# A change to a kernel

A Trainium2 kernel in raw Bass. Each change is traced through the code before it is run; then its result is given, and at the end why.

## The inputs

From the reference program:

~~~python
kernel_name = 'mk_vit_tower_d1_tok_img4096_r4_5c1ca8'
~~~

The reference program's inputs, by name, type and shape:

~~~text
x: float32 [64, 128, 64, 2]
L0_tok_log_dt: float32 [128, 2]
L0_tok_Lambda: float32 [64, 2]
L0_attn_Wq: float32 [1024, 1024]
L0_attn_Wk: float32 [1024, 256]
L0_attn_Wv: float32 [1024, 256]
L0_attn_Wo: float32 [1024, 1024]
L0_ffn_A: float32 [8, 16, 1024]
L0_ffn_B: float32 [8, 1024, 16]
L0_ffn_Wr: float32 [8, 1024]
L0_ffn_br: float32 [8]
~~~

## The kernel

This version passes the check below. Parts that the changes do not touch are left out, as marked.

~~~python
from contextlib import ExitStack
import concourse.bass as bass
import numpy as np
from concourse import mybir
f32 = mybir.dt.float32
f16 = mybir.dt.float16
ALU = mybir.AluOpType
ACT = mybir.ActivationFunctionType
AX = mybir.AxisListType
P = 128
NB = 64
T = 128
D = 1024
NS = 64
H, G, HD = 32, 8, 32
HG = H // G
# ... lines 17 to 19 left out
WS = 64.0
INV_WS = 1.0 / WS
LN_EPS = 1e-5
RECIP_EPS = 1e-7
SEG = 32
HALF = D // 2
DIG = HALF // SEG
# ... lines 27 to 32 stand in the diff
QUAD = PAIRS // 2
ZR = 4
SUMMED = (2, 3, 7)
MAGIC = 12582912.0
INV_2PI = 0.15915494309189535
TWO_PI_HI = 6.28125
TWO_PI_LO = 2.0 * float(np.pi) - 6.28125
PI_SAFE = 3.1415925
C_IDENT, C_MASK = 0, 128
# ... lines 42 to 44 left out
def constants():
# ... lines 46 to 48 left out
    inv_freq = (1.0 / np.float32(ROPE_BASE) ** (np.arange(0, HD, 2, dtype=np.float32) / HD)).astype(np.float32)
    freqs = np.arange(T, dtype=np.float32)[:, None] * inv_freq[None]
    cos, sin = np.cos(freqs).astype(np.float64), np.sin(freqs).astype(np.float64)
    for at_c, at_s, s in ((C_QC, C_QS, -INV_WS / np.sqrt(HD)), (C_KC, C_KS, INV_WS)):
        c[:, at_c:at_c + HD] = np.concatenate([cos, cos], 1) * s
        c[:, at_s:at_s + HD] = np.concatenate([-sin, sin], 1) * s
# ... lines 55 to 64 left out
def vit_layer(nc, x, log_dt, lam, wq, wk, wv, wo, fa, fb, wr, br, consts, h0, out):
    with ExitStack() as keep:
        def sbk(name, shape, dt=f32):
            return keep.enter_context(nc.sbuf_tensor(name, shape, dt))
        W = {
            "cst": sbk("cst", [P, C_N]),
            "ident16": sbk("ident16", [P, P], f16),
            "br_all": sbk("br_all", [P, NF]),
            "wq_hi": sbk("wq_hi", [P, KC, D], f16), "wq_lo": sbk("wq_lo", [P, KC, D], f16),
            "wo_hi": sbk("wo_hi", [P, KC, D], f16), "wo_lo": sbk("wo_lo", [P, KC, D], f16),
            "wkv_hi": sbk("wkv_hi", [P, KC, 512], f16), "wkv_lo": sbk("wkv_lo", [P, KC, 512], f16),
            "aw_hi": sbk("aw_hi", [P, KC, AW], f16), "aw_lo": sbk("aw_lo", [P, KC, AW], f16),
            "bm_hi": sbk("bm_hi", [P, D], f16), "bm_lo": sbk("bm_lo", [P, D], f16),
        }
        s4_stage(nc, x, log_dt, lam, wq, wk, wv, wo, fa, fb, wr, br, consts, h0, W)
        layer_stage(nc, h0, out, W)
V_Z, V_X, V_F, N_PRE = 8, 14, 19, 54
def s4_stage(nc, x, log_dt, lam, wq, wk, wv, wo, fa, fb, wr, br, consts, h0, W):
    with ExitStack() as ctx:
        def sb(name, shape, dt=f32):
            return ctx.enter_context(nc.sbuf_tensor(name, shape, dt))
        def sem(name):
            return ctx.enter_context(nc.semaphore(name))
        cst = W["cst"]
        ident = cst[:, C_IDENT:C_IDENT + P]
# ... lines 90 to 130 left out
        hps = [[ctx.enter_context(nc.psum_tensor(f"hps{i}{j}", [P, 512], f32)) for j in range(2)] for i in range(2)]
        xps = [[ctx.enter_context(nc.psum_tensor(f"xps{i}{j}", [P, 512], f32)) for j in range(2)] for i in range(2)]
# ... lines 133 to 158 left out
        h_v = h0.rearrange("c (j s) l -> s c j l", s=2)
# ... lines 160 to 170 left out
        def table(eng, k, j, s, ring):
            return eng.tensor_tensor(
# ... lines 173 to 175 left out
        with nc.Block() as block:
            @block.sync
            def _(sp):
                sp.dma_start(ldt, log_dt.rearrange("t r -> (t r)").partition_broadcast(P)).then_inc(small_in, 16)
                for r in range(2):
                    sp.dma_start(lam_p[r * NS:(r + 1) * NS, :], lam).then_inc(small_in, 16)
                sp.dma_start(cst[:, :], consts).then_inc(small_in, 16)
                sp.dma_start(W["br_all"][:, :], br.partition_broadcast(P)).then_inc(small_in, 16)
                for i in range(2):
                    sp.sem_inc(h_sent[i], 32)
                def load_x(k):
                    for s in range(2):
                        sp.dma_start(xq[64 * s:64 * s + 64, :, :],
                                     x_v[s, :, bass.ds(k * PAIRS, PAIRS), :]).then_inc(x_in, 16)
                def chunk(cc, h, last):
                    k = 2 * cc + h
                    if not last:
                        sp.wait_ge(xd_done, k + 1)
# ... lines 194 to 196 left out
                    for j in range(PAIRS):
                        if j in (0, 2, 4):
                            n = j // 2
                            sp.wait_ge(w_lo, 3 * k + n + 1)
                            ring = (3 * h + n) % 2
                            for at, src in srcs[n]:
                                sp.dma_start(wst[ring][:, at:at + src.shape[1]],
                                             src[rows_, :]).then_inc(w_in[ring], 16)
                        pair = k * PAIRS + j
                        sp.wait_ge(h_copied, 2 * pair + 6)
                        for s in range(2):
                            sp.dma_start(h_v[s, :, bass.ds(pair, 1), :].rearrange("c j l -> c (j l)"),
                                         hout[j % 2][64 * s:64 * s + 64, :]).then_inc(h_sent[j % 2], 16)
                load_x(0)
                sp.dma_start(fa_st[:, :], fa.rearrange("h r d -> (h r) d")).then_inc(ffn_in, 16)
                sp.dma_start(wr_st[:, :], wr).then_inc(ffn_in, 16)
                for h in range(NF):
                    sp.dma_start(fb_st[:, :, h * R:(h + 1) * R],
                                 fb[h].rearrange("(k p) r -> p k r", p=P)).then_inc(ffn_in, 16)
                with sp.Fori(0, CHUNKS // 2 - 1) as cc:
# ... lines 217 to 220 left out
                for i in range(2):
                    sp.wait_ge(h_sent[i], 32 * (T // 4) + 32)
            @block.gpsimd
            def _(pool):
                pool.sem_inc(z_p, 1)
# ... lines 226 to 236 left out
                def digits_i(k, ring):
# ... lines 238 to 243 left out
                    nc.gpsimd.tensor_tensor(u[ring][:, 1, :, :], m3[:, :, :], m4[:, :, :],
                                            ALU.subtract).then_inc(tab_p, 1)
# ... lines 246 to 271 left out
                for n in range(5):
                    pool.wait_ge(ffn_hi, n + 1)
                    hi, _, scaled = ffn_parts(n, "hi")
                    lo = ffn_parts(n, "lo")[0]
                    nc.gpsimd.tensor_tensor(lo, scaled, hi, ALU.subtract).then_inc(ffn_lo, 1)
                pool.wait_ge(pre_v, N_PRE)
                digits_i(0, 0)
                with pool.Fori(0, CHUNKS // 2 - 1) as cc:
# ... lines 280 to 284 left out
            def _(act):
                act.sem_inc(h_copied, 4)
# ... lines 287 to 295 left out
                def split_x(k, ring, first):
# ... lines 297 to 300 left out
                    for n in range(3):
                        last = nc.scalar.activation(xd[ring][:, :, n, :], parts[:, :, :, n % 2], ACT.Copy)
                    last.then_inc(xd_done, 1)
                def weight_hi(cc, h, n):
# ... lines 305 to 307 left out
                    nc.scalar.activation(W[name + "_hi"][:, bass.ds(k, 1), :].rearrange("p k n -> p (k n)"),
                                         wst[ring][:, 0:width], ACT.Copy, scale=WS).then_inc(w_hi, 1)
                def chunk(cc, h, last):
                    k = 2 * cc + h
                    for j in range(PAIRS):
# ... lines 313 to 322 left out
                        for n in range(2):
                            nc.scalar.activation(hout[j % 2][:, n * HALF:(n + 1) * HALF], hps[j % 2][n][:, :],
                                                 ACT.Copy).then_inc(h_copied, 1)
# ... lines 326 to 336 left out
                for n in range(5):
                    act.wait_ge(ffn_t, n + 1)
                    dst, src, scaled = ffn_parts(n, "hi")
                    nc.scalar.activation(dst, src, ACT.Copy, scale=WS)
                    nc.scalar.activation(scaled, src, ACT.Copy, scale=WS).then_inc(ffn_hi, 1)
                with act.Fori(0, CHUNKS // 2 - 1) as cc:
# ... lines 343 to 347 left out
            def _(dve):
# ... lines 349 to 355 left out
                def angles_a(k):
# ... lines 357 to 363 left out
                    V.tensor_scalar(turns[:, :, :], turns[:, :, :], MAGIC, None, ALU.subtract).then_inc(tab_v, 1)
# ... lines 365 to 406 left out
                def weight_lo(k, h, n):
# ... lines 408 to 410 left out
                    hi, lo = (W[name + s][:, bass.ds(k, 1), :].rearrange("p k n -> p (k n)") for s in ("_hi", "_lo"))
                    V.scalar_tensor_tensor(lo, wst[ring][:, 0:width], WS, hi, ALU.mult, ALU.subtract).then_inc(w_lo, 1)
# ... lines 413 to 437 left out
                dve.sem_inc(z_v, 1)
                dve.sem_inc(w_lo, 2)
                dve.sem_inc(xw_v, 4)
# ... lines 441 to 459 left out
                step(V.tensor_scalar(pk, pk, MAGIC, None, ALU.subtract))
# ... lines 461 to 484 left out
                step(V.scalar_tensor_tensor(dr, nd_r[:, 1, :], lam_p[:, 0:1], t0, ALU.mult, ALU.subtract),
# ... lines 486 to 495 left out
                step(V.tensor_tensor(gr, gr, q0, ALU.mult),
                     V.tensor_tensor(gi, t0, t1, ALU.subtract))
                step(V.tensor_tensor(gi, gi, q0, ALU.mult),
                     V.tensor_scalar(t1, gr, im_row, None, ALU.mult))
                step(V.tensor_scalar(t0, gi, im_row, None, ALU.mult),
                     V.scalar_tensor_tensor(ss[:, :], gi, neg_re_row, t1, ALU.mult, ALU.subtract))
                step(V.scalar_tensor_tensor(rr[:, :], gr, re_row, t0, ALU.mult, ALU.subtract))
# ... lines 503 to 506 left out
                V.tensor_copy(W["ident16"][:, :], ident)
                dve.wait_ge(ffn_lo, 5)
                with dve.Fori(0, CHUNKS // 2 - 1) as cc:
# ... lines 510 to 514 left out
            def _(pe):
                def transposes(k, h, q, ring):
                    pe.wait_ge(xd_done, k + 1)
                    pe.wait_ge(xw_v, 2 * q + 1)
                    for swap in range(2):
                        for j in range(QUAD):
                            parts = xd[h][:, QUAD * ring + j, swap:swap + 2, :].rearrange("p r n -> p (r n)")
                            last = pe.transpose(xps[ring][swap][:, j * P:(j + 1) * P], parts, ident)
# ... lines 523 to 546 left out
                pe.sem_inc(z_used, ZR)
                pe.wait_ge(small_in, 80)
                pe.wait_ge(ffn_in, 16 * (2 + NF))
                for n in range(5):
                    for k in range(KC if n == 2 else 4):
                        if n == 2:
                            last = pe.transpose(fps[n][:, k * NF:(k + 1) * NF], wr_st[:, k * P:(k + 1) * P],
                                                ident[0:NF, 0:NF])
                        elif n < 2:
                            at = (4 * n + k) * P
                            last = pe.transpose(fps[n][:, k * P:(k + 1) * P], fa_st[:, at:at + P], ident)
                        else:
                            last = pe.transpose(fps[n][:, k * P:(k + 1) * P], fb_st[:, 4 * (n - 3) + k, :], ident)
# ... lines 560 to 562 left out
                with pe.Fori(0, CHUNKS // 2 - 1) as cc:
# ... lines 564 to 567 left out
def layer_stage(nc, h0, out, W):
    with ExitStack() as ctx:
        def sb(name, shape, dt=f32):
            return ctx.enter_context(nc.sbuf_tensor(name, shape, dt))
        def sem(name):
            return ctx.enter_context(nc.semaphore(name))
        cst, ident16 = W["cst"], W["ident16"]
        ident = cst[:, C_IDENT:C_IDENT + P]
        mask = cst[:, C_MASK:C_MASK + P]
        h_ln = sb("h_ln", [P, D])
        h_res = sb("h_res", [P, D])
        xn = [sb(f"xn{i}", [P, D]) for i in range(2)]
        xt_hi = [sb(f"xt_hi{i}", [P, KC, P], f16) for i in range(2)]
        xt_lo = [sb(f"xt_lo{i}", [P, KC, P], f16) for i in range(2)]
        bn = [sb(f"bn{i}", [P, 12]) for i in range(2)]
        mv = [sb(f"mv{i}", [P, 2]) for i in range(2)]
        nrm = [sb(f"nrm{i}", [P, 8]) for i in range(2)]
        rt_c = sb("rt_c", [P, 512])
        rt_s = sb("rt_s", [P, 512])
        qr = sb("qr", [P, 512])
        qs = sb("qs", [P, H, 2, 2, HD], f16)
        kt_c = sb("kt_c", [P, G * HD])
        kt_s = sb("kt_s", [P, G * HD])
# ... lines 591 to 598 stand in the diff
        smin = [sb(f"smin{i}", [P, HG]) for i in range(2)]
# ... lines 600 to 607 stand in the diff
        z8 = sb("z8", [P, NF])
        e8 = sb("e8", [P, NF])
        w8 = sb("w8", [P, NF])
        s8 = sb("s8", [P, 4])
        ls = sb("ls", [P, P])
        ls_hi = sb("ls_hi", [P, P], f16)
# ... lines 614 to 620 stand in the diff
        pc = ctx.enter_context(nc.psum_tensor("pc", [P, 512], f32))
        tq = ctx.enter_context(nc.psum_tensor("tq", [P, 1024], f16))
        tx = ctx.enter_context(nc.psum_tensor("tx", [P, 512], f32))
        tx16 = tx[:, :].bitcast(f16)
        ln_in = sem("ln_in")
        res_in = sem("res_in")
# ... lines 627 to 633 stand in the diff
        wo_done = sem("wo_done")
        ctx_used = sem("ctx_used")
        low_done = sem("low_done")
        out_done = sem("out_done")
        xt_done = [sem(f"xt_done{i}") for i in range(2)]
        kt_done = sem("kt_done")
        lst_done = sem("lst_done")
# ... lines 641 to 647 stand in the diff
        xth_done = [sem(f"xth_done{i}") for i in range(2)]
        low_e = sem("low_e")
        lsh_done = sem("lsh_done")
        qh_done = sem("qh_done")
        kh_done = sem("kh_done")
        vh_done = sem("vh_done")
# ... lines 654 to 660 stand in the diff
        kv_used = sem("kv_used")
        q_used = sem("q_used")
        h1_done = sem("h1_done")
        h2_done = sem("h2_done")
        low_v = sem("low_v")
        lsl_done = sem("lsl_done")
        qd_done = sem("qd_done")
# ... lines 668 to 672 left out
        vl_done = sem("vl_done")
        p_norm = sem("p_norm")
        FIRST, LAST = 3, NB - 3
        def has(b):
            return not isinstance(b, int) or 0 <= b < NB
        def reached(eng, s, per, b, k=0):
            if isinstance(b, int):
                if b < 0 or per * b + k == 0:
                    return
                if b >= NB:
                    b, k = NB, 0
# ... lines 684 to 689 stand in the diff
            for m, (s, per, ahead, k) in enumerate(tiles):
                if isinstance(i, int) or m == (n - 1) % len(tiles):
                    reached(pe, s, per, i + ahead - (m >= n), k)
        def wo_free(eng, b, g):
            if g < KC - 1:
                reached(eng, ctx_used, KC - 1, b - 1, g + 1)
            else:
                reached(eng, wo_done, 2, b)
        PA = ((kv_used, 1, 1, 1), (h1_done, 2, -1, 1), (q_used, 2, 1, 2))
        PB = ((h2_done, 2, -2, 1), (h1_done, 2, -1, 2), (low_v, 5, -1, 5))
        PC = ((h2_done, 2, -2, 2), (q_used, 2, 1, 1))
        TX = ((xtl_done[0], 2, 1, 2), (lsl_done, 1, -2, 1), (kt_copied, 2, 1, 1), (xtl_done[1], 2, -1, 1),
# ... lines 702 to 727 stand in the diff
            @block.tensor
            def _(pe):
                def products(ps, x_hi, x_lo, name, cols, k0, k1):
                    w_hi, w_lo = W[name + "_hi"], W[name + "_lo"]
                    for k in range(k0, k1):
                        pe.matmul(ps, x_hi[:, k, :], w_hi[:, k, cols], start=(k == 0), stop=False)
# ... lines 734 to 736 left out
                def scores(i, s):
# ... lines 738 to 743 left out
                    for j in range(HG):
# ... lines 745 to 747 left out
                def q_transpose(b, g):
                    if not has(b):
                        return
                    reached(pe, qd_done, 2, b, 1 + g // (G // 2))
                    reached(pe, qt_copied, G, b, g)
                    for j in range(HG):
                        last = pe.transpose(tq[:, j * P:(j + 1) * P],
# ... lines 755 to 778 stand in the diff
                        return
                    reached(pe, ln_x[w], 1, b, 1)
                    bank_free(pe, i, TX, n)
                    for j in range(4):
                        at = (4 * tile + j) * P
                        last = pe.transpose(tx[:, j * P:(j + 1) * P], xn[w][:, at:at + P], ident)
# ... lines 785 to 842 left out
                    last = products(pb[:, 0:AW], xt_hi[1], xt_lo[1], "aw", slice(0, AW), k0, k1)
                    if k1 == KC:
                        last.then_inc(low_done, 1)
                def ls_transpose(i):
                    if not has(i - 2):
                        return
# ... lines 849 to 855 stand in the diff
                            wo_half(i, 0, 0, 2)
                        if s == 3:
                            wo_half(i, 1, 2, 3)
                        if s == 6:
                            q_half(i, 0, 6, 8)
                        if s == 7:
                            x_transpose(1, i - 1, 1, i, 4)
                        q_transpose(*group(i, s + 1))
                        if s == 2:
                            wo_half(i, 0, 2, 3)
                        if s == 4:
                            wo_half(i, 1, 4, 6)
                        if s == 5:
# ... lines 869 to 875 stand in the diff
                        if s == 1:
                            kv(i, 5, 6)
                            ls_transpose(i)
                            kv(i, 6, 8)
                        if s == 2:
                            wo_half(i, 0, 3, 4)
# ... lines 882 to 885 left out
                            q_half(i, 0, 0, 1)
                            wo_half(i, 0, 7, 8)
                        if s == 5:
                            q_half(i, 0, 3, 4)
                        if s == 6:
                            q_half(i, 1, 2, 3)
# ... lines 892 to 898 stand in the diff
                            out_half(i, 0)
                            out_half(i, 1)
                        if s == 2:
                            wo_half(i, 1, 1, 2)
                        if s == 3:
                            wo_half(i, 1, 3, 4)
# ... lines 905 to 916 left out
                bodies(pe, body)
            @block.scalar
            def _(act):
                A = nc.scalar
                def copy_qt(b, g):
                    if not has(b):
                        return
                    reached(act, qt_done, G, b, g + 1)
                    pb_, pg = group(b, g - 2)
                    reached(act, s_done, G, pb_, pg + 1)
                    A.activation(qt[g % 2][:, :], tq[:, 0:HG * P], ACT.Copy).then_inc(qt_copied, 1)
                def exps(b, g):
# ... lines 929 to 946 stand in the diff
                    reached(act, pv_done, G, b, g + 1)
                    wo_free(act, b, g)
                    A.activation(ctx_hi[:, g, :], pv_ps[:, 0:P], ACT.Copy).then_inc(ctxh_done, 1)
                def norm_root(w, b):
                    if not has(b):
                        return
                    reached(act, ln_v[w], 8, b, 4)
                    A.activation(nrm[w][:, 1:2], nrm[w][:, 0:1], ACT.Ln).then_inc(ln_y[w], 1)
                    reached(act, ln_y[w], 2, b, 1)
                    A.activation(nrm[w][:, 2:3], nrm[w][:, 1:2], ACT.Exp, scale=-0.5).then_inc(ln_y[w], 1)
                def norm_apply(w, b):
# ... lines 958 to 961 left out
                    A.activation(xn[w][:, :], (h_ln, h1)[w][:, :], ACT.Identity, bias=nrm[w][:, 6:7],
                                 scale=nrm[w][:, 5:6]).then_inc(ln_x[w], 1)
                def xt_high(w, b, tile):
# ... lines 965 to 967 left out
                    A.activation(xt_hi[w][:, 4 * tile:4 * tile + 4, :],
                                 tx[:, :].rearrange("p (k t) -> p k t", k=4), ACT.Copy).then_inc(xth_done[w], 1)
                def copy_kt_a(b):
# ... lines 971 to 973 left out
                    A.activation(kt[:, 0:4, :], tx16[:, 0:4 * P].rearrange("p (k t) -> p k t", k=4),
                                 ACT.Copy).then_inc(kt_copied, 1)
                def q_high_b(b):
# ... lines 977 to 980 left out
                    A.activation(qs[:, 16:32, 0, 0, :], qr[:, :].rearrange("p (h d) -> p h d", d=HD),
                                 ACT.Copy).then_inc(qh_done, 1)
                def k_high(b):
                    if not has(b):
                        return
                    reached(act, k_sum, 1, b, 1)
# ... lines 987 to 998 stand in the diff
                    reached(act, low_v, 5, b, 2)
                    A.activation(e8[:, :], z8[:, :], ACT.Exp, bias=s8[:, 0:1],
                                 accum_out=s8[:, 1:2]).then_inc(low_e, 1)
                def ls_high(b):
                    if not has(b):
                        return
# ... lines 1005 to 1026 stand in the diff
                        if s == 5:
                            norm_root(1, i - 1)
                            norm_apply(0, i + 2)
                            norm_apply(1, i - 1)
                            copy_kt_a(i + 1)
                        if s == 6:
                            xt_high(1, i - 1, 1)
                        if s == 7:
                            xt_high(0, i + 2, 0)
                A.preload_act_table_set("natural_log_exp_and_others")
                bodies(act, body)
            @block.vector
            def _(dve):
                V = nc.vector
                def mask_min(b, g):
# ... lines 1042 to 1044 left out
                    pb_, pg = group(b, g - 2)
                    reached(dve, exp_done, G, pb_, pg + 1)
                    hold_waits(dve)
                    for j in range(HG):
                        V.tensor_tensor_reduce(sm[g % 2][:, j * P:(j + 1) * P], s_ps[:, j * P:(j + 1) * P],
                                               mask, 1.0, 3e38, ALU.add, ALU.min,
                                               smin[g % 2][:, j:j + 1]).then_inc(masked, 1)
                def reciprocals(b, g):
                    if not has(b):
# ... lines 1054 to 1064 stand in the diff
                    reached(dve, ctxh_done, G, b, g + 1)
                    V.tensor_tensor(ctx_lo[:, g, :], pv_ps[:, 0:P], ctx_hi[:, g, :], ALU.subtract).then_inc(ctxl_done, 1)
                def norm_half(w, src, b, half):
                    V.bn_stats(bn[w][:, 6 * half:6 * half + 6], src[:, 512 * half:512 * half + 512]).then_inc(ln_v[w], 1)
                def norm_stats(w, b):
                    reached(dve, ln_v[w], 8, b, 2)
                    hold_waits(dve)
# ... lines 1072 to 1086 left out
                def norm1_stats(b):
                    if not has(b):
                        return
                    dve.wait_ge(ln_in, 16 * b + 16)
                    norm_half(0, h_ln, b, 0)
                    norm_half(0, h_ln, b, 1)
                    norm_stats(0, b)
                def xt_low(w, b, tile):
# ... lines 1095 to 1097 left out
                    V.tensor_tensor(xt_lo[w][:, 4 * tile:4 * tile + 4, :], tx[:, :].rearrange("p (k t) -> p k t", k=4),
                                    xt_hi[w][:, 4 * tile:4 * tile + 4, :], ALU.subtract).then_inc(xtl_done[w], 1)
                def rotate(cos_part, sin_part, src, n, at_c, at_s):
                    x4 = src.rearrange("p (h a d) -> p h a d", h=n, a=2)
                    c = cst[:, at_c:at_c + HD].unsqueeze(1).broadcast_to([P, n, HD])
                    V.tensor_tensor(cos_part.rearrange("p (h d) -> p h d", d=HD),
                                    src.rearrange("p (h d) -> p h d", d=HD), c, ALU.mult)
                    y4 = sin_part.rearrange("p (h a d) -> p h a d", h=n, a=2)
                    for a in range(2):
                        sn = cst[:, at_s + a * HD // 2:at_s + (a + 1) * HD // 2]
                        last = V.tensor_tensor(y4[:, :, a, :], x4[:, :, 1 - a, :],
                                               sn.unsqueeze(1).broadcast_to([P, n, HD // 2]), ALU.mult)
                    return last
                def kv_rotate(b):
# ... lines 1112 to 1114 left out
                    reached(dve, vl_done, 1, b)
                    reached(dve, k_sum, 1, b)
                    V.tensor_scalar(vf[:, :], pa[:, G * HD:], INV_WS, None, ALU.mult)
                    rotate(kt_c[:, :], kt_s[:, :], pa[:, 0:G * HD], G, C_KC, C_KS).then_inc(kv_used, 1)
# ... lines 1119 to 1124 left out
                def q_high_a(b):
# ... lines 1126 to 1129 left out
                    V.tensor_copy(qs[:, 0:16, 0, 0, :], qr[:, :].rearrange("p (h d) -> p h d", d=HD)).then_inc(qh_done, 1)
# ... lines 1131 to 1150 left out
                def residual1(b, half):
# ... lines 1152 to 1154 left out
                    dve.wait_ge(res_in, 16 * b + 16)
                    cols = slice(512 * half, 512 * half + 512)
                    V.scalar_tensor_tensor(h1[:, cols], (pa, pb)[half][:, :], INV_WS, h_res[:, cols],
                                           ALU.mult, ALU.add).then_inc(h1_done, 1)
                    reached(dve, h1_done, 2, b, half + 1)
# ... lines 1160 to 1162 left out
                def residual2(b, half):
# ... lines 1164 to 1166 left out
                    if half == 0:
                        reached(dve, out_sent, 16, b)
                    cols = slice(512 * half, 512 * half + 512)
                    V.scalar_tensor_tensor(h2[:, cols], (pb, pc)[half][:, :], INV_WS, h1[:, cols],
                                           ALU.mult, ALU.add).then_inc(h2_done, 1)
# ... lines 1172 to 1185 left out
                    V.tensor_scalar(w8[:, :], e8[:, :], s8[:, 2:3], FFN_SCALE * INV_WS, ALU.mult, ALU.mult).then_inc(low_v, 1)
                    reached(dve, low_v, 5, b, 4)
                    V.tensor_tensor(ls[:, :].rearrange("p (h r) -> p h r", r=R),
                                    pb[:, 0:P].rearrange("p (h r) -> p h r", r=R),
                                    w8[:, :].unsqueeze(2).broadcast_to([P, NF, R]), ALU.mult).then_inc(low_v, 1)
                def ls_low(b):
                    if not has(b):
# ... lines 1193 to 1199 stand in the diff
                        mask_min(i, s)
                        if s == 0:
                            xt_low(0, i + 1, 1)
                        if s == 1:
                            ls_low(i - 2)
                            kv_rotate(i + 1)
                            residual2(i - 2, 0)
                            q_double(i, 1)
                        if s == 2:
                            norm1_stats(i + 2)
                        if s == 4:
                            norm_refine(0, i + 2)
                            k_double(i + 1)
                        if s == 5:
                            residual1(i - 1, 1)
                        if s == 6:
                            q_rotate(i + 1, 0)
                            q_high_a(i + 1)
                        if s == 7:
                            xt_low(1, i - 1, 1)
                            copy_kt_b(i + 1)
                            q_rotate(i + 1, 1)
                        reciprocals(i, s)
                        if s == 1:
# ... lines 1224 to 1233 stand in the diff
                            residual1(i - 1, 0)
                        if s == 6:
                            q_double(i + 1, 0)
                        if s == 7:
                            xt_low(0, i + 2, 0)
                bodies(dve, body)
            @block.gpsimd
            def _(pool):
                def normalise(b, g):
# ... lines 1243 to 1245 left out
                    p3 = pr[g % 2][:, :].rearrange("p (j k) -> p j k", j=HG)
                    nc.gpsimd.tensor_tensor(p3, p3, rinv[g % 2][:, :].unsqueeze(2).broadcast_to([P, HG, P]),
                                            ALU.mult).then_inc(p_norm, 1)
                def sum_q(b, half):
# ... lines 1250 to 1252 left out
                    pb_, ph = (b, 0) if half else (b - 1, 1)
                    reached(pool, qh_done, 2, pb_, ph + 1)
                    reached(pool, ql_done, 2, pb_, ph + 1)
                    nc.gpsimd.tensor_tensor(qr[:, :], rt_c[:, :], rt_s[:, :], ALU.add).then_inc(q_sum, 1)
                def q_low(b, half):
# ... lines 1258 to 1261 left out
                    nc.gpsimd.tensor_tensor(part[:, :, 1, :], qr[:, :].rearrange("p (h d) -> p h d", d=HD),
                                            part[:, :, 0, :], ALU.subtract).then_inc(ql_done, 1)
# ... lines 1264 to 1267 left out
                    reached(pool, kh_done, 1, b)
                    reached(pool, kl_done, 1, b)
                    nc.gpsimd.tensor_tensor(kr[:, :], kt_c[:, :], kt_s[:, :], ALU.add).then_inc(k_sum, 1)
                def k_low(b):
                    if not has(b):
                        return
# ... lines 1274 to 1294 stand in the diff
                            sum_q(i + 1, 0)
                            q_low(i + 1, 0)
                bodies(pool, body)
_INS = ['x', 'L0_tok_log_dt', 'L0_tok_Lambda', 'L0_attn_Wq', 'L0_attn_Wk', 'L0_attn_Wv', 'L0_attn_Wo',
        'L0_ffn_A', 'L0_ffn_B', 'L0_ffn_Wr', 'L0_ffn_br']
def kernel(**inputs):
# ... lines 1301 to 1309 left out
    h0 = nc.dram_tensor("h0", (NB, T, D), f32).ap()
    out = nc.dram_tensor("out", (NB, T, D), f32, kind="ExternalOutput").ap()
    x, log_dt, lam, wq, wk, wv, wo, fa, fb, wr, br, consts = args
    vit_layer(nc, x, log_dt, lam, wq, wk, wv, wo, fa, fb, wr, br, consts, h0, out)
    r = run_bass_kernel_spmd(nc, [arrays], core_ids=[0])
    return r.results[0]["out"]
~~~

## The check

Each version is built for the chip and then run in the instruction-level simulator with its race detector on. The run must end, and the outputs must be finite and agree with the reference within bounds. A version can fail by a data race, a semaphore race, a deadlock, NaN or inf, wrong values, a read of memory that it has not written, or a refusal by the build. The simulator fills memory that was never written with NaN and refuses most reads of bytes that still belong to an earlier tile.

## Change 1, to the kernel above

~~~diff
--- before.py
+++ after.py
@@ -27,6 +27,7 @@
 NPOS = DIG + SEG
 FFN_SCALE = 2.0 * NF
 ROPE_BASE = 500000.0
+RP = 4
 TC = 16
 CHUNKS = T // TC
 PAIRS = TC // 2
@@ -591,8 +592,8 @@
         kr = sb("kr", [P, G * HD])
         ks = sb("ks", [P, G, 2, 2, HD], f16)
         vf = sb("vf", [P, G * HD])
-        v_hi = sb("v_hi", [P, G * HD], f16)
-        v_lo = sb("v_lo", [P, G * HD], f16)
+        v_hi = [sb(f"v_hi{i}", [P, G * HD], f16) for i in range(2)]
+        v_lo = [sb(f"v_lo{i}", [P, G * HD], f16) for i in range(2)]
         qt = [sb(f"qt{i}", [P, HG * P], f16) for i in range(2)]
         kt = sb("kt", [P, G, P], f16)
         sm = [sb(f"sm{i}", [P, HG * P]) for i in range(2)]
@@ -600,8 +601,8 @@
         pr = [sb(f"pr{i}", [P, HG * P]) for i in range(2)]
         rsum = [sb(f"rsum{i}", [P, HG]) for i in range(2)]
         rinv = [sb(f"rinv{i}", [P, HG]) for i in range(2)]
-        pt_hi = sb("pt_hi", [P, HG * P], f16)
-        pt_lo = sb("pt_lo", [P, HG * P], f16)
+        p16 = [sb(f"p16{i}", [P, 2 * HG * P], f16) for i in range(2)]
+        pt = [sb(f"pt{i}", [P, 2 * HG, P], f16) for i in range(RP)]
         ctx_hi = sb("ctx_hi", [P, G, P], f16)
         ctx_lo = sb("ctx_lo", [P, G, P], f16)
         h1 = sb("h1", [P, D])
@@ -614,7 +615,6 @@
         ls_lo = sb("ls_lo", [P, P], f16)
         h2 = sb("h2", [P, D])
         s_ps = ctx.enter_context(nc.psum_tensor("s_ps", [P, 512], f32))
-        pt_ps = ctx.enter_context(nc.psum_tensor("pt_ps", [P, 512], f32))
         pv_ps = ctx.enter_context(nc.psum_tensor("pv_ps", [P, 512], f32))
         pa = ctx.enter_context(nc.psum_tensor("pa", [P, 512], f32))
         pb = ctx.enter_context(nc.psum_tensor("pb", [P, 512], f32))
@@ -627,7 +627,8 @@
         out_sent = sem("out_sent")
         s_done = sem("s_done")
         qt_done = sem("qt_done")
-        pt_done = sem("pt_done")
+        pt_in = [sem(f"pt_in{i}") for i in range(RP)]
+        sp_held = sem("sp_held")
         pv_done = sem("pv_done")
         kv_done = sem("kv_done")
         q_done = sem("q_done")
@@ -641,7 +642,7 @@
         qt_copied = sem("qt_copied")
         kt_copied = sem("kt_copied")
         exp_done = sem("exp_done")
-        pth_done = sem("pth_done")
+        ph_done = sem("ph_done")
         ctxh_done = sem("ctxh_done")
         ln_y = [sem(f"ln_y{i}") for i in range(2)]
         ln_x = [sem(f"ln_x{i}") for i in range(2)]
@@ -654,7 +655,7 @@
         waits_held = sem("waits_held")
         masked = sem("masked")
         rinv_done = sem("rinv_done")
-        ptl_done = sem("ptl_done")
+        pl_done = sem("pl_done")
         ctxl_done = sem("ctxl_done")
         ln_v = [sem(f"ln_v{i}") for i in range(2)]
         xtl_done = [sem(f"xtl_done{i}") for i in range(2)]
@@ -684,6 +685,8 @@
             eng.wait_ge(s, per * b + k)
         def hold_waits(dve):
             dve.sem_inc(waits_held, 1)
+        def landed(eng, b, g):
+            reached(eng, pt_in[g % RP], 16 * (G // RP), b, 16 * (g // RP + 1))
         def group(i, s):
             return (i - 1, s + G) if s < 0 else (i + 1, s - G) if s >= G else (i, s)
         def bank_free(pe, i, tiles, n):
@@ -702,26 +705,41 @@
               (xtl_done[1], 2, -1, 2), (kt_copied, 2, 1, 2), (xtl_done[0], 2, 2, 1))
         def bodies(eng, body):
             for i in range(-2, FIRST):
-                body(i)
-            with eng.Fori(FIRST, LAST) as i:
-                body(i)
+                body(i, i % 2)
+            with eng.Fori(0, (LAST - FIRST) // 2) as c:
+                body(2 * c + FIRST, FIRST % 2)
+                body(2 * c + (FIRST + 1), (FIRST + 1) % 2)
             for i in range(LAST, NB + 2):
-                body(i)
+                body(i, i % 2)
         with nc.Block() as block:
             @block.sync
             def _(sp):
                 def row(ap, b):
                     return ap[bass.ds(b, 1), :, :].rearrange("b t d -> (b t) d")
-                def body(i):
-                    if has(i - 1):
-                        reached(sp, h1_done, 2, i - 1)
-                        sp.dma_start(h_res[:, :], row(h0, i - 1)).then_inc(res_in, 16)
-                    if has(i - 2):
-                        reached(sp, h2_done, 2, i - 2, 2)
-                        sp.dma_start(row(out, i - 2), h2[:, :]).then_inc(out_sent, 16)
-                    if has(i + 3):
-                        reached(sp, ln_x[0], 1, i + 2, 1)
-                        sp.dma_start(h_ln[:, :], row(h0, i + 3)).then_inc(ln_in, 16)
+                def p_transpose(b, g):
+                    if not has(b):
+                        return
+                    reached(sp, pl_done, G, b, g + 1)
+                    sp.sem_inc(sp_held, 1)
+                    pb_, pg = group(b, g - RP)
+                    reached(sp, pv_done, G, pb_, pg + 1)
+                    sp.sem_inc(sp_held, 1)
+                    sp.dma_start_transpose(pt[g % RP][:, :, :], p16[g % 2][:, :]).then_inc(pt_in[g % RP], 16)
+                def body(i, odd):
+                    for s in range(G):
+                        if s == 0 and has(i - 1):
+                            reached(sp, h1_done, 2, i - 1)
+                            sp.sem_inc(sp_held, 1)
+                            sp.dma_start(h_res[:, :], row(h0, i - 1)).then_inc(res_in, 16)
+                        if s == 2 and has(i - 2):
+                            reached(sp, h2_done, 2, i - 2, 2)
+                            sp.sem_inc(sp_held, 1)
+                            sp.dma_start(row(out, i - 2), h2[:, :]).then_inc(out_sent, 16)
+                        if s == 6 and has(i + 3):
+                            reached(sp, ln_x[0], 1, i + 2, 1)
+                            sp.sem_inc(sp_held, 1)
+                            sp.dma_start(h_ln[:, :], row(h0, i + 3)).then_inc(ln_in, 16)
+                        p_transpose(*group(i, s - 1))
                 sp.dma_start(h_ln[:, :], row(h0, 0)).then_inc(ln_in, 16)
                 bodies(sp, body)
                 sp.wait_ge(out_sent, 16 * NB)
@@ -755,24 +773,16 @@
                                             qs[:, HG * g + j, :, :, :].rearrange("p a b d -> p (a b d)"),
                                             ident16[:, :])
                     last.then_inc(qt_done, 1)
-                def p_transpose(b, g):
-                    if not has(b):
-                        return
-                    reached(pe, p_norm, G, b, g + 1)
-                    reached(pe, ptl_done, G, b, g)
-                    for j in range(HG):
-                        last = pe.transpose(pt_ps[:, j * P:(j + 1) * P], pr[g % 2][:, j * P:(j + 1) * P], ident)
-                    last.then_inc(pt_done, 1)
-                def values(b, g):
-                    if not has(b):
-                        return
-                    reached(pe, ptl_done, G, b, g + 1)
+                def values(b, g, odd):
+                    if not has(b):
+                        return
+                    landed(pe, b, g)
                     reached(pe, vl_done, 1, b, 1)
                     reached(pe, ctxl_done, G, b, g)
-                    for n, (v, pt) in enumerate(((v_hi, pt_hi), (v_lo, pt_hi), (v_hi, pt_lo))):
+                    for n, (v, lo) in enumerate(((v_hi[odd], 0), (v_lo[odd], 0), (v_hi[odd], HG))):
                         for j in range(HG):
                             last = pe.matmul(pv_ps[j * HD:(j + 1) * HD, 0:P], v[:, g * HD:(g + 1) * HD],
-                                             pt[:, j * P:(j + 1) * P], start=(n == 0), stop=(n == 2))
+                                             pt[g % RP][:, lo + j, :], start=(n == 0), stop=(n == 2))
                     last.then_inc(pv_done, 1)
                 def x_transpose(w, b, tile, i, n):
                     if not has(b):
@@ -849,7 +859,7 @@
                     reached(pe, low_v, 5, i - 2, 5)
                     bank_free(pe, i, TX, 1)
                     pe.transpose(tx[:, 0:P], ls[:, :], ident).then_inc(lst_done, 1)
-                def body(i):
+                def body(i, odd):
                     for s in range(G):
                         scores(i, s)
                         if s == 2:
@@ -869,7 +879,7 @@
                             q_half(i, 0, 1, 3)
                         if s == 6:
                             q_half(i, 1, 0, 2)
-                        values(*group(i, s - 2))
+                        values(*group(i, s - 3), (odd - (s < 3)) % 2)
                         if s == 0:
                             x_transpose(0, i + 1, 1, i, 0)
                             kv(i, 0, 2)
@@ -892,7 +902,6 @@
                         if s == 7:
                             q_half(i, 1, 6, 8)
                             k_transpose(i + 1, 1, i, 5)
-                        p_transpose(*group(i, s - 1))
                         if s == 0:
                             kv(i, 2, 5)
                         if s == 1:
@@ -929,18 +938,20 @@
                     if not has(b):
                         return
                     pb_, pg = group(b, g - 2)
-                    reached(act, pt_done, G, pb_, pg + 1)
+                    reached(act, pl_done, G, pb_, pg + 1)
                     for j in range(HG):
                         reached(act, masked, 4 * G, b, 4 * g + j + 1)
                         last = A.activation(pr[g % 2][:, j * P:(j + 1) * P], sm[g % 2][:, j * P:(j + 1) * P], ACT.Exp,
                                             bias=smin[g % 2][:, j:j + 1], scale=-1.0,
                                             accum_out=rsum[g % 2][:, j:j + 1])
                     last.then_inc(exp_done, 1)
-                def pt_high(b, g):
-                    if not has(b):
-                        return
-                    reached(act, pt_done, G, b, g + 1)
-                    A.activation(pt_hi[:, :], pt_ps[:, :], ACT.Copy).then_inc(pth_done, 1)
+                def p_high(b, g):
+                    if not has(b):
+                        return
+                    reached(act, p_norm, G, b, g + 1)
+                    pb_, pg = group(b, g - 2)
+                    landed(act, pb_, pg)
+                    A.activation(p16[g % 2][:, 0:HG * P], pr[g % 2][:, :], ACT.Copy).then_inc(ph_done, 1)
                 def ctx_high(b, g):
                     if not has(b):
                         return
@@ -987,12 +998,12 @@
                     reached(act, kt_done, 2, b)
                     A.activation(ks[:, :, 0, 0, :], kr[:, :].rearrange("p (h d) -> p h d", d=HD),
                                  ACT.Copy).then_inc(kh_done, 1)
-                def v_high(b):
+                def v_high(b, odd):
                     if not has(b):
                         return
                     reached(act, kv_used, 1, b, 1)
-                    reached(act, pv_done, G, b)
-                    A.activation(v_hi[:, :], vf[:, :], ACT.Copy).then_inc(vh_done, 1)
+                    reached(act, pv_done, G, b - 1)
+                    A.activation(v_hi[odd][:, :], vf[:, :], ACT.Copy).then_inc(vh_done, 1)
                 def router_exp(b):
                     if not has(b):
                         return
@@ -1005,22 +1016,23 @@
                     reached(act, lst_done, 1, b, 1)
                     reached(act, out_done, 2, b)
                     A.activation(ls_hi[:, :], tx[:, 0:P], ACT.Copy).then_inc(lsh_done, 1)
-                def body(i):
+                def body(i, odd):
                     for s in range(G):
                         copy_qt(*group(i, s + 1))
                         if s == 0:
                             xt_high(0, i + 1, 1)
                         if s == 1:
                             ls_high(i - 2)
-                            v_high(i)
+                        if s == 2:
+                            v_high(i + 1, 1 - odd)
                         if s == 4:
                             k_high(i + 1)
                             norm_root(0, i + 2)
                         exps(i, s)
-                        ctx_high(*group(i, s - 2))
+                        ctx_high(*group(i, s - 3))
                         if s == 6:
                             xt_high(1, i - 1, 0)
-                        pt_high(*group(i, s - 1))
+                        p_high(*group(i, s - 1))
                         if s == 0:
                             q_high_b(i)
                             router_exp(i - 2)
@@ -1054,11 +1066,12 @@
                         return
                     reached(dve, exp_done, G, b, g + 1)
                     V.reciprocal(rinv[g % 2][:, :], rsum[g % 2][:, :]).then_inc(rinv_done, 1)
-                def pt_low(b, g):
-                    if not has(b):
-                        return
-                    reached(dve, pth_done, G, b, g + 1)
-                    V.tensor_tensor(pt_lo[:, :], pt_ps[:, :], pt_hi[:, :], ALU.subtract).then_inc(ptl_done, 1)
+                def p_low(b, g):
+                    if not has(b):
+                        return
+                    reached(dve, ph_done, G, b, g + 1)
+                    V.tensor_tensor(p16[g % 2][:, HG * P:], pr[g % 2][:, :], p16[g % 2][:, 0:HG * P],
+                                    ALU.subtract).then_inc(pl_done, 1)
                 def ctx_low(b, g):
                     if not has(b):
                         return
@@ -1193,7 +1206,7 @@
                         return
                     reached(dve, lsh_done, 1, b, 1)
                     V.tensor_tensor(ls_lo[:, :], tx[:, 0:P], ls_hi[:, :], ALU.subtract).then_inc(lsl_done, 1)
-                def body(i):
+                def body(i, odd):
                     for s in range(G):
                         if s == 0:
                             router_max(i - 2)
@@ -1224,10 +1237,10 @@
                             residual2(i - 2, 1)
                         if s == 5:
                             norm_refine(1, i - 1)
-                        ctx_low(*group(i, s - 2))
+                        ctx_low(*group(i, s - 3))
                         if s == 6:
                             xt_low(1, i - 1, 0)
-                        pt_low(*group(i, s - 1))
+                        p_low(*group(i, s - 1))
                         if s == 0:
                             router_weights(i - 2)
                         if s == 4:
@@ -1274,21 +1287,21 @@
                     reached(pool, kh_done, 1, b, 1)
                     nc.gpsimd.tensor_tensor(ks[:, :, 1, 0, :], kr[:, :].rearrange("p (h d) -> p h d", d=HD),
                                             ks[:, :, 0, 0, :], ALU.subtract).then_inc(kl_done, 1)
-                def v_low(b):
+                def v_low(b, odd):
                     if not has(b):
                         return
                     reached(pool, vh_done, 1, b, 1)
-                    nc.gpsimd.tensor_tensor(v_lo[:, :], vf[:, :], v_hi[:, :], ALU.subtract).then_inc(vl_done, 1)
-                def body(i):
+                    nc.gpsimd.tensor_tensor(v_lo[odd][:, :], vf[:, :], v_hi[odd][:, :], ALU.subtract).then_inc(vl_done, 1)
+                def body(i, odd):
                     for s in range(G):
                         if s == 0:
                             sum_q(i, 1)
                         normalise(i, s)
                         if s == 0:
-                            v_low(i)
                             q_low(i, 1)
                         if s == 2:
                             sum_k(i + 1)
+                            v_low(i + 1, 1 - odd)
                         if s == 3:
                             k_low(i + 1)
                         if s == 5:
~~~

### Trace

1. The hunks, in order.
 - `RP = 4` is added.
 - `v_hi`/`v_lo` become pairs. `pt_hi`/`pt_lo` become `p16` (2 slots, [P,1024] f16) and `pt` (4 slots, [P,8,P] f16).
 - Bank `pt_ps` goes. Semaphores become `pt_in[4]`, `sp_held`, `ph_done`, `pl_done`.
 - `landed` is new. `bodies` unrolls by two and passes a parity.
 - Sync issues eight transposing DMAs per body, with three plain DMAs at s=0, 2, 6.
 - PE loses `p_transpose`; `values` moves from s-2 to s-3.
 - ACT: `exps` waits `pl_done`, `p_high` writes p16, and `v_high` moves to block i+1 at s=2.
 - DVE: `p_low` and `ctx_low` change. Pool: `v_low` moves to i+1 at s=2.

2. Loop coverage. Fori(0, (61-3)//2) gives c=0..28: c=0 runs 3 and 4, c=14 runs 31 and 32, c=28 runs 59 and 60. Python bodies run -2..2 and 61..65. The passed parities are 1 then 0, equal to i%2, and -2%2=0, -1%2=1. All five engines' `body` accept two arguments. Coverage closes.

3. Does parity follow the block? At s<3, `values(*group(i, s - 3), (odd - (s < 3)) % 2)` handles block i-1 with flipped parity. `v_high(i + 1, 1 - odd)` writes block i+1's slot. Block 0 is written in body -1 (odd=1, slot 0) and read in body 0 at s=3 with slot 0. Block 63 is written in body 62, slot 1; its group 7 is read in body 64 at s=2 with (0-1)%2=1. Matches.

4. `pt_in` values. 16*(8//4)=32 per block. Group 0 waits pt_in[0]>=32b+16 and group 4 waits 32b+32; group 7 waits pt_in[3]>=32b+32. Can two transposes share one semaphore in flight? The second waits `pv_done` for group g-4, and PE's `values` for g-4 waited `landed`. ACT's wait for g-2 precedes `pl_done` of g, hence precedes the transpose of g+2 that next increments that semaphore. The Trainium skill wants one semaphore per in-flight slot and the full 16; both hold.

5. Is p16 overwritten while a DMA reads it? `p_high(b,g)` runs `landed(act, pb_, pg)` for g-2, the last user of slot g%2. For b=0, g=0 the block is -1 and no wait is needed. `p_low` waits `ph_done` before its half, and sync waits `pl_done` g+1 before the DMA, so both halves are written before the read.

6. Is `pt[g%4]` overwritten under a matmul? The wait on `pv_done` 8*pb+pg+1 for g-4 covers it; the increment sits on the last matmul, and the skill says matmuls complete in program order. Closed.

7. `pr`, `rsum`, `rinv`. The old `pt_done` wait protected pr from PE; readers are now p_high and p_low. `exps(g)` waits `pl_done` of g-2, behind `ph_done` of g-2, behind `p_norm` of g-2, behind `rinv_done`. The chain covers sm/rsum/rinv reuse as well.

8. `v_hi`/`v_lo`/`vf`. `v_high(b)` waits `pv_done` >= 8(b-1), all groups through block b-2, the last user of the slot. `v_low` follows `vh_done` b+1. `kv_rotate` still waits `reached(dve, vl_done, 1, b)`, so vf of b-1 has been read. `values(b)` waits `vl_done` b+1. No gap.

9. Deadlock through sync's single queue? At s=2 it waits `h2_done` 2(i-2)+2. `residual2(i - 2, 1)` sits under `if s == 1` on DVE, after `reciprocals(i,1)`, and `out_half` is at PE s=1. `exps(i,1)` needs `p_low(i-1,7)` at DVE s=0, then `p_high(i-1,7)`, then the landing of (i-1,5), issued at sync body i-1 s=6. None needs sync s=2 of body i.

10. Sync s=6 waits `ln_x[0]` of i+2, from ACT s=5. That ACT step first needs `pl_done` (i,3), `pv_done` (i,2) and the landing of (i,2), issued at sync s=3. `norm_root(1, i-1)` needs residual1's second half at DVE s=5; the printed feeders on PE lie at s=5 or before. No cycle appears. At body -2, ln_x of block 0 comes from the initial h_ln load.

11. ACT s=2 `v_high(i+1)` waits for `values(i-1,7)` on PE s=2. That needs the transpose of (i-1,7), issued at sync s=0, and `ctx_low(i-1,6)` at DVE s=1; PE's scores(i,2) needs ACT s=1. Pool's `v_low` at s=2 follows `normalise(i,2)`. No loop there.

12. `wo_half(i,0,0,2)` stands before values(i-1,7) on PE s=2. If it waited for all eight context groups, it would hang. Its waits are left out; the printed `wo_free` releases context chunk by chunk, and printed k=7 for half 0 follows values at s=2. The printed lines show no cycle.

13. ctx reuse: `ctx_high(i,0)` now at s=3 waits ctx_used 7(i-1)+1; this is later than before, hence easier. pv_ps is single, guarded by `ctxl_done` b,g before each `values`.

14. Plain DMAs. h_res load i-1 waits h1_done 2(i-1); h_out at s=2 precedes the next body's `residual2(...,0)` wait of 16b. `sp_held` has no waiter, so its increments cannot race. The final wait 16*NB is kept.

15. Transposing DMA legality. Source and destination are f16 SBUF, 128 partitions, issued from sync: HWDGE, one transposing stream, as the Trainium skill's DMA page demands. It also asks for 32-byte alignment; addresses come from the allocator, unseen, with 8- and 16-byte rows declared earlier. pt[:, lo+j, :] is the transpose of p16 columns 128(lo+j), so hi is 0..3 and lo 4..7, as `values` uses them. Values are hi*hi + lo_v*hi + hi_v*lo, the same three products.

16. Space. The layer adds 1 KiB (v) + 4 + 8 - 2 = 11 KiB; large tensors come to roughly 170 KiB, far below 208. PSUM falls to 7 banks.

17. Weighing. No fault found is certain. The riskiest new access is the DMA's read of p16 against the next `p_high`, closed by `landed(act, pb_, pg)`. Residual risks are the hidden `wo_half` waits and the transpose's alignment. The forecast is a pass.

Verdict before the run: it passes the check (chance of passing: 77 in 100).

### Result

The version passed the check. It also gave the right result on a Trainium2 chip.

## Why change 1 passed

A near version deadlocked:

~~~text
DeadlockException: Deadlock detected!
simulate(): machine quiescent with 10 timeline(s) still parked — deadlock:
  Core 0: PL waits for ACT, ACT waits for PE, PE waits for DVE, DVE waits for PL.
  The program has branches, so an instruction said to be still to come may never run.
  Core 0: PL is stuck at I-9101 (TensorTensor, kernel.py:1288): vh_done (Sem161) is 1 and must be >= 2. ACT I-6328 (Activation, kernel.py:1001) would add 1, but ACT is stuck at it; 5 more instructions would add to it.
[cut]
~~~

From that version to this one (the hunks that bear on the fault; 7 others are left out):

~~~diff
--- before.py
+++ after.py
@@ -593,6 +593,6 @@
         ks = sb("ks", [P, G, 2, 2, HD], f16)
         vf = sb("vf", [P, G * HD])
-        v_hi = sb("v_hi", [P, G * HD], f16)
-        v_lo = sb("v_lo", [P, G * HD], f16)
+        v_hi = [sb(f"v_hi{i}", [P, G * HD], f16) for i in range(2)]
+        v_lo = [sb(f"v_lo{i}", [P, G * HD], f16) for i in range(2)]
         qt = [sb(f"qt{i}", [P, HG * P], f16) for i in range(2)]
         kt = sb("kt", [P, G, P], f16)
@@ -875,5 +880,5 @@
                         if s == 6:
                             q_half(i, 1, 0, 2)
-                        values(*group(i, s - 3))
+                        values(*group(i, s - 3), (odd - (s < 3)) % 2)
                         if s == 0:
                             x_transpose(0, i + 1, 1, i, 0)
@@ -994,10 +999,10 @@
                     A.activation(ks[:, :, 0, 0, :], kr[:, :].rearrange("p (h d) -> p h d", d=HD),
                                  ACT.Copy).then_inc(kh_done, 1)
-                def v_high(b):
+                def v_high(b, odd):
                     if not has(b):
                         return
                     reached(act, kv_used, 1, b, 1)
-                    reached(act, pv_done, G, b)
-                    A.activation(v_hi[:, :], vf[:, :], ACT.Copy).then_inc(vh_done, 1)
+                    reached(act, pv_done, G, b - 1)
+                    A.activation(v_hi[odd][:, :], vf[:, :], ACT.Copy).then_inc(vh_done, 1)
                 def router_exp(b):
                     if not has(b):
@@ -1012,5 +1017,5 @@
                     reached(act, out_done, 2, b)
                     A.activation(ls_hi[:, :], tx[:, 0:P], ACT.Copy).then_inc(lsh_done, 1)
-                def body(i):
+                def body(i, odd):
                     for s in range(G):
                         copy_qt(*group(i, s + 1))
@@ -1201,5 +1207,5 @@
                     reached(dve, lsh_done, 1, b, 1)
                     V.tensor_tensor(ls_lo[:, :], tx[:, 0:P], ls_hi[:, :], ALU.subtract).then_inc(lsl_done, 1)
-                def body(i):
+                def body(i, odd):
                     for s in range(G):
                         if s == 0:
@@ -1282,10 +1288,10 @@
                     nc.gpsimd.tensor_tensor(ks[:, :, 1, 0, :], kr[:, :].rearrange("p (h d) -> p h d", d=HD),
                                             ks[:, :, 0, 0, :], ALU.subtract).then_inc(kl_done, 1)
-                def v_low(b):
+                def v_low(b, odd):
                     if not has(b):
                         return
                     reached(pool, vh_done, 1, b, 1)
-                    nc.gpsimd.tensor_tensor(v_lo[:, :], vf[:, :], v_hi[:, :], ALU.subtract).then_inc(vl_done, 1)
-                def body(i):
+                    nc.gpsimd.tensor_tensor(v_lo[odd][:, :], vf[:, :], v_hi[odd][:, :], ALU.subtract).then_inc(vl_done, 1)
+                def body(i, odd):
                     for s in range(G):
                         if s == 0:
~~~

The riskiest place is the value split. `values` now runs at `group(i, s - 3)`, so the last group of block i-1 is multiplied at PE s=2 of body i.

The near version's `reached(act, pv_done, G, b)` in `v_high` needed that very group. Its call is in a hunk left out; it was most likely still `v_high(i)` at s=1, as in the kernel before change 1. The message has Pool at the `v_low` instruction with `vh_done` 1 and needing 2, so block 1, and ACT stuck at `v_high`. ACT waits for PE: `pv_done` must reach 8. The message does not name the other two waits. DVE on Pool is likely `reached(dve, vl_done, 1, b)` in `kv_rotate(i + 1)`. PE on DVE is likely a bank or context wait. The first entry of `PA` is `kv_used`, which only that `kv_rotate` raises, and `ctx_low` of group 6 of block 0 comes later in DVE s=1. A score wait is unlikely, since `mask_min(i, 1)` stands before `kv_rotate`.

Here the changed wait cuts the ring. `v_hi` and `v_lo` are pairs, so `reached(act, pv_done, G, b - 1)` is enough to protect the slot. The slack it gives lets `v_high(i + 1, 1 - odd)` at s=2 and Pool's `v_low(i + 1, 1 - odd)` produce a block one body ahead; with the old wait that earlier position would hang as well. `kv_rotate(i + 1)` then needs `v_low(i)`, done in body i-1. The group awaited at ACT s=2 needs `ctx_low` of group 6, whose `ctx_high` is already past at ACT s=1. The rule, that a queue stuck at a wait issues nothing behind it, is seen in the code and message.

The trace in hindsight. The forecast was right. Steps 8 and 11 decided it: `v_high` waits for 8(b-1), the groups through block b-2, and PE s=2 can reach the last group without ACT s=2. One sentence of step 7 is loose, without effect on the verdict: the wait of `exps(g)` on `pl_done` does not itself order the reuse of `sm`. DVE's `mask_min` rewrites `sm`, and its own wait `reached(dve, exp_done, G, pb_, pg + 1)` protects it. Step 11 left out the DVE wait `reached(dve, vl_done, 1, b)` in `kv_rotate`, the likely link from DVE to Pool in the near version.

Step 7 rests on the left-out waits of `normalise`, step 12 on those of `wo_half`, and step 10 partly on unseen PE lines. The "roughly 170 KiB" of step 16 is an estimate, since `AW` and `C_N` are not printed. The result settles the doubts over `wo_half`, space and the transpose's alignment for this build, and the chip run gave the right result.

To carry over. When a consumer is moved a step later in a software pipeline, check each wait for its last group of the previous block against the queue position of that wait, and follow what the stalled queue still owes the consumer, including buffer-release waits such as the one on `vl_done`.
